# A change to a kernel

A Trainium2 kernel in raw Bass. Each change is traced through the code before it is run; then its result is given, and at the end why.

## The inputs

The reference program's inputs, by name, type and shape:

~~~text
L0_attn_hidden_states: float32 [2, 512, 256]
L0_attn_Wq: float32 [256, 256]
L0_attn_Wk: float32 [256, 256]
L0_attn_Wv: float32 [256, 256]
L0_attn_Wb: float32 [256, 16]
L0_attn_bb: float32 [16]
L0_attn_Wo: float32 [256, 256]
L0_ffn_gate_w: float32 [64, 256]
L0_ffn_w_gate: float32 [64, 96, 256]
L0_ffn_w_up: float32 [64, 96, 256]
L0_ffn_w_down: float32 [64, 256, 96]
L1_attn_Wq: float32 [256, 256]
L1_attn_bq: float32 [256]
L1_attn_Wk: float32 [256, 256]
L1_attn_bk: float32 [256]
L1_attn_Wv: float32 [256, 256]
L1_attn_bv: float32 [256]
L1_attn_Wo: float32 [256, 256]
L1_attn_bo: float32 [256]
L1_ffn_gate_w: float32 [8, 256]
L1_ffn_w1: float32 [8, 512, 256]
L1_ffn_w2: float32 [8, 256, 512]
L1_ffn_w3: float32 [8, 512, 256]
~~~

## The kernel

This version passes the check below. Parts that the changes do not touch are left out, as marked.

~~~python
from contextlib import ExitStack
import numpy as np
import concourse.bass as bass
from concourse import mybir
ALU = mybir.AluOpType
ACT = mybir.ActivationFunctionType
F32 = mybir.dt.float32
BF16 = mybir.dt.bfloat16
U32 = mybir.dt.uint32
I32 = mybir.dt.int32
AX = mybir.AxisListType
P = 128
N, D = 1024, 256
NT = N // P
KT = D // P
T = 512
H, HD = 16, 16
# ... lines 18 to 27 left out
SCALE = HD ** -0.5
EPS = 1e-5
E0, F0, K0 = 64, 96, 8
# ... lines 31 to 39 left out
def build_kernel(nc, a, out):
    with ExitStack() as ctx:
        def sb(name, shape, dt=F32):
            return ctx.enter_context(nc.sbuf_tensor(name, shape, dt))
        def sem(name):
            return ctx.enter_context(nc.semaphore(name))
        scores = ctx.enter_context(nc.psum_tensor("scores", [P, 2, 3 * 512], F32))
        misc = ctx.enter_context(nc.psum_tensor("misc", [P, 2, 512], F32))
        X = sb("X", [P, NT, D])
        xnT = sb("xnT", [P, KT, N])
# ... lines 50 to 56 left out
        identf = cf[:, 0:128]
# ... lines 58 to 60 left out
        onesf = cf[:, 1160:1161]
# ... lines 62 to 69 left out
        s_var, s_std, s_xn = sem("variance"), sem("std"), sem("xn_tile")
        s_tr, s_xnT = sem("transposed"), sem("xnT_quarter")
# ... lines 72 to 91 left out
            def link(ins):
                count[0] += 1
                ins.then_inc(s, 1)
                eng.wait_ge(s, count[0])
            return link
        def dve_norm(dve, link, n, xn, tiles=range(NT)):
            lo, hi = tiles.start, tiles.stop
            for t in tiles:
                ins = nc.vector.bn_stats(stats[:, t, :], X[:, t, :])
            link(ins)
            for t in tiles:
                ins = nc.vector.bn_aggr(mv[:, t, :], stats[:, t, :])
            ins.then_inc(s_var, 1)
            dve.wait_ge(s_std, n + 1)
            link(nc.vector.reciprocal(rstd[:, lo:hi], std[:, lo:hi]))
            for t in tiles:
                nc.vector.tensor_scalar(xn[:, t, :], X[:, t, :], mv[:, t, 0:1], rstd[:, t:t + 1],
                                        ALU.subtract, ALU.mult).then_inc(s_xn, 1)
        def act_std(act, n, tiles=range(NT)):
            lo, hi = tiles.start, tiles.stop
            act.wait_ge(s_var, n + 1)
            nc.scalar.activation(std[:, lo:hi], mv[:, lo:hi, 1], ACT.Sqrt, bias=eps[:, 0:1]).then_inc(s_std, 1)
        def pe_transposes(pe, n, src, ready, pairs=range(NT // 2)):
            for p in pairs:
                ready(p)
                if 4 * n + p - 1 > 0:
                    pe.wait_ge(s_xnT, 4 * n + p - 1)
                for k in range(KT):
                    for t in range(2):
                        c = (2 * k + t) * P
                        ins = nc.tensor.transpose(misc[:, p % 2, c:c + P],
                                                  src[:, 2 * p + t, k * P:(k + 1) * P], identf)
                ins.then_inc(s_tr, 1)
        def act_transposes(act, n, pairs=range(NT // 2)):
            for p in pairs:
                act.wait_ge(s_tr, 4 * n + p + 1)
                nc.scalar.copy(xnT[:, :, 2 * P * p:2 * P * (p + 1)],
                               misc[:, p % 2, :].rearrange("p (k n) -> p k n", k=KT)).then_inc(s_xnT, 1)
        def xn_ready(pe, l):
            return lambda p: pe.wait_ge(s_xn, NT * l + 2 * p + 2)
        with ExitStack() as att:
            def sba(name, shape, dt=F32):
                return att.enter_context(nc.sbuf_tensor(name, shape, dt))
# ... lines 135 to 222 left out
            with nc.Block() as block:
                @block.tensor
                def _(pe):
                    pe.wait_ge(s_w, 16 * 8)
                    pe_transposes(pe, 0, AO, xn_ready(pe, 0))
                    pe.wait_ge(s_xnT, 4)
                    def project(w):
                        c, (hg, b) = w % 2, unit(w // 2)
                        if w >= 3:
                            pe.wait_ge(s_rf, w)
                        for rot in range(2):
                            to = scores[:, w, rot * 512:rot * 512 + T] if w < 2 else misc[:, rot, :]
                            for k in range(KT):
                                ins = nc.tensor.matmul(to, wqk[:, 2 * c + rot, k, hg * P:(hg + 1) * P],
                                                       xnT[:, k, b * T:(b + 1) * T],
                                                       start=(k == 0), stop=(k == KT - 1))
                        ins.then_inc(s_pj, 1)
# ... lines 240 to 305 left out
                    def turn_g(u):
                        pe.wait_ge(s_ng, u + 1)
                        nc.tensor.transpose(scores[0:GH * NI, 1, 1024:1024 + P], ng[:], identf).then_inc(s_gt, 1)
# ... lines 309 to 326 left out
                    def join(u, q):
# ... lines 328 to 332 left out
                        for h in range(GH):
                            x = h * NI + it
                            if li == 1:
                                ins = nc.tensor.matmul(misc[0:64, 1, 64 * h:64 * h + 64], T1[64:128, q % 2, h, :],
                                                       XT[64:128, x, 64:128], start=True, stop=True)
                                continue
                            for lo, hi in PAIRS:
                                if lo.start == 0:
                                    nc.tensor.matmul(misc[hi, 1, 32 * h:32 * h + 32], turned[hi, :, x],
                                                     T1[hi, q % 2, h, 0:32], start=True, stop=True, skip_group_check=True,
                                                     tile_position=(hi.start, hi.start))
                                ins = nc.tensor.matmul(misc[lo, 1, 32 * h:32 * h + 32], T1[hi, q % 2, h, 0:32],
# ... lines 345 to 347 left out
                    def solve(u):
                        last = u + 1 == UNITS
                        for it in range(NI):
                            if it:
                                pe.wait_ge(s_uv, 4 * u + it)
                                for hh in range(2):
                                    for jt in range(it):
                                        for g in range(4):
                                            h = 4 * hh + g
                                            ins = nc.tensor.matmul(misc[32 * g:32 * g + 32, 0, hh * P:(hh + 1) * P],
# ... lines 358 to 364 left out
                                for hh in range(2):
                                    ins = nc.tensor.transpose(misc[:, 0, hh * P:(hh + 1) * P],
                                                              bankT[:, hh * P:(hh + 1) * P], identf)
                                ins.then_inc(s_st1, 1)
                            pe.wait_ge(s_r, 4 * u + it + 1)
                            for hh in range(2):
                                for g in range(4):
                                    h = 4 * hh + g
                                    ins = nc.tensor.matmul(misc[32 * g:32 * g + 32, 1, hh * P:(hh + 1) * P],
# ... lines 374 to 382 left out
                            for hh in range(2):
                                ins = nc.tensor.transpose(misc[:, 1, hh * P:(hh + 1) * P],
                                                          bankT[:, 256 + hh * P:256 + (hh + 1) * P], identf)
                            ins.then_inc(s_ut, 1)
                    def attend(u, hh):
                        pe.wait_ge(s_fa, use(1, u) + 4 * (hh + 1))
                        for jt in range(NI):
                            for g in range(4):
                                h, o = 4 * hh + g, OFF[jt]
                                ins = nc.tensor.matmul(misc[32 * g:32 * g + 32, hh, jt * P:T], U[:, jt, h, :],
                                                       Eu(u)[:, h, o:o + T - jt * P], start=(jt == 0),
                                                       stop=(jt == NI - 1), skip_group_check=True)
                        ins.then_inc(s_o, 1)
                    def turn_outputs(u, hh):
                        pe.wait_ge(s_oc, 2 * u + hh + 1)
                        for it in range(NI):
                            ins = nc.tensor.transpose(misc[:, hh, it * P:(it + 1) * P], bankT[:, it * P:(it + 1) * P], identf)
# ... lines 400 to 410 left out
                    project(2)
                    pe.wait_ge(s_mr, 2)
                    key_scores(0, [0, 1])
                    project(3)
                    key_scores(0, [2, 3, 4])
                    project(4)
                    key_scores(0, [5, 6, 7])
                    project(5)
                    project(6)
                    denominators(0)
                    project(7)
# ... lines 422 to 471 left out
                    pe_transposes(pe, 1, AO, lambda p: pe.wait_ge(s_ao, 2 * UNITS))
                    pe.wait_ge(s_xnT, 8)
                    pe.wait_ge(s_wol, 16)
                    for t in range(NT):
                        if t >= 2:
                            pe.wait_ge(s_xw, t - 1)
                        for k in range(KT):
                            ins = nc.tensor.matmul(misc[:, t % 2, 0:D], xnT[:, k, t * P:(t + 1) * P],
# ... lines 480 to 482 left out
                def _(dve):
# ... lines 484 to 487 left out
                    dve_norm(dve, link, 0, AO)
# ... lines 489 to 491 left out
                    def rotate_and_split(w):
                        dve.wait_ge(s_pj, w + 1)
                        a0, a1 = ropes[:, 0, :], ropes[:, 1, :]
                        straight, swapped = (scores[:, w, 0:T], scores[:, w, 512:512 + T]) if w < 2 else (misc[:, 0, :], misc[:, 1, :])
                        nc.vector.tensor_tensor(a0, straight, cosT, ALU.mult)
                        ins = nc.vector.tensor_tensor(a1, swapped, sinT, ALU.mult)
                        link(ins)
                        nc.vector.sem_inc(s_rf, 1)
                        link(nc.vector.tensor_tensor(a0, a0, a1, ALU.add))
# ... lines 501 to 510 left out
                    link(nc.vector.tensor_tensor(bcol, bcol, bb[:].unsqueeze(1).to_broadcast([P, NT, H]), ALU.add))
                    def maxima(u, m, slot):
                        c, h = m // 8, m % 8
                        dve.wait_ge(s_sa, 16 * u + m + 1)
                        nc.vector.tensor_reduce(bm[:, c, h, :],
                                                scores[:, slot, 0:WIDE].rearrange("p (a n) -> p a n", n=P),
                                                AX.X, ALU.max).then_inc(s_fd, 1)
# ... lines 518 to 520 left out
                        for it in range(NI):
                            first = ROWAT[it] // P
                            ins = nc.vector.tensor_reduce(
                                nm[:, c, :].rearrange("p (h i) -> p h i", i=NI)[:, :, it],
                                bm[:, c, :, first:first + it + 1], AX.X, ALU.max, negate=True)
# ... lines 526 to 549 left out
                    def scale(u):
# ... lines 551 to 557 left out
                        link(nc.vector.scalar_tensor_tensor(
                            out=ng[:].rearrange("p (h i) -> p h i", i=NI),
                            in0=den[:].rearrange("p (h i) -> p h i", i=NI), scalar=-1.0, in1=beta,
                            op0=ALU.mult, op1=ALU.mult))
# ... lines 562 to 569 left out
                    def invert(u):
                        link(nc.vector.tensor_tensor(
                            LB[:], LB[:], G[:].unsqueeze(1).to_broadcast([P, SB, SB]), ALU.mult))
                        Yc = Y[:].rearrange("p (c two) i -> p two c i", two=2)
                        done = {0: inverted[0], 1: inverted[0]}
                        for k in range(SB - 1):
# ... lines 576 to 578 left out
                            for x, n in parities:
# ... lines 580 to 582 left out
                                nc.vector.tensor_tensor(
                                    part, Yc[:, x, 0:n, k:k + 1].to_broadcast([P, n, w]),
                                    LB[:, k:k + 1, k + 1:SB].to_broadcast([P, n, w]), ALU.mult).then_inc(s_inv, 1)
                                inverted[0] += 1
                                products[x] = part, inverted[0]
                            for x, n in parities:
# ... lines 589 to 591 left out
                                nc.vector.tensor_tensor(below, below, part, ALU.add).then_inc(s_inv, 1)
# ... lines 593 to 599 left out
                    def scaled_sums(u, q):
# ... lines 601 to 605 left out
                        g_ = ng[:].rearrange("p (h i) -> p h i", i=NI)[:, :, it].unsqueeze(2)
                        for hi in (slice(64, 128),) if li else (PAIRS[0][1], PAIRS[1][1]):
                            ins = nc.vector.tensor_tensor(
                                T1[hi, q % 2, :, 0:n], misc[hi, 0, 0:GH * n].rearrange("p (h n) -> p h n", h=GH),
                                g_[hi].to_broadcast([hi.stop - hi.start, GH, n]), ALU.mult)
                        ins.then_inc(s_t1, 1)
                    def solved(u):
                        hg, b = unit(u)
                        for it in range(NI):
                            v = VB[:, b * NI + it, hg * P:(hg + 1) * P].rearrange("p (h d) -> p h d", d=HD)
                            g_ = ng[:].rearrange("p (h i) -> p h i", i=NI)[:, :, it].unsqueeze(2).to_broadcast([P, GH, HD])
                            r = R[:, :, 0:HD]
                            if it:
                                dve.wait_ge(s_s, 3 * u + it)
                                nc.vector.tensor_copy(bankT[:, 0:256], misc[:, 0, 0:256]).then_inc(s_sn, 1)
                                dve.wait_ge(s_st1, 3 * u + it)
                                link(nc.vector.tensor_tensor(
                                    r, misc[:, 0, 0:2 * P].rearrange("p (h d) -> p h d", d=32)[:, :, 0:HD], g_, ALU.mult))
                                nc.vector.tensor_tensor(r, r, v, ALU.add).then_inc(s_r, 1)
# ... lines 625 to 627 left out
                            nc.vector.tensor_copy(bankT[:, 256:512], misc[:, 1, 0:256]).then_inc(s_un, 1)
# ... lines 629 to 631 left out
                            nc.vector.tensor_copy(U[:, it, :, 0:HD],
                                                  misc[:, 1, 0:2 * P].rearrange("p (h d) -> p h d", d=32)[:, :, 0:HD]
                                                  ).then_inc(s_uv, 1)
                    def outputs(u):
                        hg, b = unit(u)
                        for hh in range(2):
                            dve.wait_ge(s_ot, 2 * u + hh + 1)
                            o4 = misc[:, hh, :].rearrange("p (i g d) -> p i g d", i=NI, g=4)
# ... lines 640 to 643 left out
                            nc.vector.tensor_tensor(
                                AO[:, b * NI:(b + 1) * NI, c:c + 4 * HD].rearrange("p i (g d) -> p i g d", g=4),
                                o4[:, :, :, 0:HD], rec[:].unsqueeze(3).to_broadcast([P, NI, 4, HD]),
                                ALU.mult).then_inc(s_ao, 1)
# ... lines 648 to 671 left out
                    for t in range(NT):
                        dve.wait_ge(s_wo, t + 1)
                        nc.vector.tensor_tensor(X[:, t, :], misc[:, t % 2, 0:D], X[:, t, :], ALU.add).then_inc(s_xw, 1)
                    dve.wait_ge(s_xw, NT)
                @block.scalar
                def _(act):
                    act.wait_ge(s_eps, 1)
                    act_std(act, 0)
                    act_transposes(act, 0)
                    for t in range(NT):
                        act.wait_ge(s_v, t + 1)
                        nc.scalar.copy(VB[:, t, :], misc[:, t % 2, 0:D + H]).then_inc(s_vc, 1)
                    def rows(u, c):
# ... lines 685 to 687 left out
                        nc.scalar.copy(mrow[:, c, :], scores[0:96, c, WIDE:WIDE + 64].bitcast(BF16)).then_inc(s_mr, 1)
                    def exps(u, c, h):
                        k = use(c, u) + h
                        act.wait_ge(s_sc, k + 1)
                        nc.scalar.activation(Eu(u)[:, h, :], scores[:, k % 2, 0:WIDE], ACT.Exp,
                                             scale=SCALE).then_inc(s_fa, 1)
                    def key_softmax(u):
# ... lines 695 to 699 left out
                        for s in range(2):
                            for it in range(NI):
                                to, of = diagonal_block(u, s, it)
                                nc.scalar.copy(to, of).then_inc(s_ga, 1)
                        act.wait_ge(s_den, u + 1)
                        nc.scalar.copy(bankD[:], scores[:, 1, 0:512]).then_inc(s_dc, 1)
                    def fill_XT(u, s):
                        rows = slice(SB * s, SB * (s + 1))
                        nc.scalar.copy(XT[rows, :, rows], turned[rows].rearrange("p i e -> p e i")).then_inc(s_xt, 1)
                    def joined(u, q):
# ... lines 710 to 713 left out
                        if li == 1:
                            ins = nc.scalar.copy(xt[0:64, :, 64:128],
                                                 misc[0:64, 1, :].rearrange("p (h n) -> p h n", h=GH))
                        else:
                            nc.scalar.copy(xr[32:64, :, 0:32],
                                           misc[32:64, 1, 0:256].rearrange("p (h n) -> p h n", h=GH))
                            for lo, hi in PAIRS:
                                ins = nc.scalar.copy(xt[lo, :, hi],
                                                     misc[lo, 1, 0:256].rearrange("p (h n) -> p h n", h=GH))
                        ins.then_inc(s_lv, 1)
                    def copy_outputs(u, hh):
# ... lines 725 to 727 left out
                        nc.scalar.copy(bankT[:], misc[:, hh, :]).then_inc(s_oc, 1)
# ... lines 729 to 760 left out
                    act_transposes(act, 1)
                @block.gpsimd
                def _(pool):
# ... lines 764 to 771 left out
                    pool.wait_ge(s_xn, NT)
# ... lines 773 to 795 left out
                def _(sp):
                    sp.dma_start(X[:], a["x"].rearrange("(t p) d -> p t d", p=P)).then_inc(s_x, 16)
# ... lines 798 to 843 left out
                    sp.dma_start(X[:], a["x"].rearrange("(t p) d -> p t d", p=P)).then_inc(s_x, 16)
        w13 = sb("w13", [P, E1, KT, 2 * F1])
        w2 = sb("w2", [P, E1, FT, D])
        w1 = sb("w_lin", [P, 4, KT, D])
        bias = sb("bias_lin", [P, 3, KT])
        bo = sb("bo", [P, D])
        s_lw = sem("lin_weights")
        ig = sb("gather_slots", [P, NT, K0], U32)
        w8 = sb("w8", [P, NT, K0])
        NG = 16
        s_gb = [sem(f"rows_moved{j}") for j in range(NG)]
        s_acc0 = sem("row_added")
        gb = sb("gb", [P, NG, D])
        def levels(j):
            return NT if j < K0 else 0
        def gather_at(g):
            return (g % NT, g // NT) if g < NG else ((g - NG) // (K0 - 2), 2 + (g - NG) % (K0 - 2))
        with ExitStack() as moe:
            def sbm(name, shape, dt=F32):
                return moe.enter_context(nc.sbuf_tensor(name, shape, dt))
            xn = sbm("xn_moe", [P, NT, D])
# ... lines 865 to 874 left out
            m8 = sbm("m8", [P, NT, K0])
            V8g = sbm("V8g", [P, NT, K0])
            V8s = sbm("V8s", [P, NT, K0])
            isc = sbm("scatter_slots", [P, NT, K0], U32)
# ... lines 879 to 885 left out
            yb = xnT[:].rearrange("p k n -> p (k n)").rearrange("p (y t d) -> p y t d", y=NY, t=2)
# ... lines 887 to 900 left out
            with nc.Block() as block:
                @block.tensor
                def _(pe):
                    pe_transposes(pe, 2, xn, xn_ready(pe, 1))
                    pe.wait_ge(s_xnT, 12)
                    pe.wait_ge(s_gw, 16)
                    for t in range(NT):
                        for k in range(KT):
                            ins = nc.tensor.matmul(scores[:, 0, t * E0:(t + 1) * E0], xnT[:, k, t * P:(t + 1) * P],
# ... lines 910 to 918 left out
                    def turn(j, i):
                        pe.wait_ge(s_lx[j], (i + 1) * 16)
                        for k in range(KT):
                            for t in range(2):
                                c = (2 * k + t) * P
                                ins = nc.tensor.transpose(misc[:, j % 2, c:c + P], xg[:, j, t, k * P:(k + 1) * P], identf)
                        ins.then_inc(s_t, 1)
# ... lines 926 to 932 left out
                    def turn_hidden(j, e):
                        pe.wait_ge(s_h, e + 1)
                        for t in range(2):
                            ins = nc.tensor.transpose(scores[0:F0, j % 2, 512 + t * P:512 + (t + 1) * P],
                                                      hid[:, j % 2, t, :], identf)
# ... lines 938 to 947 left out
                    def body(i, first, last):
                        for j in range(NB):
                            e = NB * i + j
                            if not (last and j == NB - 1):
                                turn((j + 1) % NB, i + (j + 1) // NB)
# ... lines 953 to 960 left out
                    turn(0, 0)
# ... lines 962 to 966 left out
                def _(dve):
                    link = chain(dve, s_dv2)
                    dve_norm(dve, link, 1, xn)
# ... lines 970 to 972 left out
                    link(nc.vector.tensor_reduce(mx[:], lg, AX.X, ALU.max))
                    nc.vector.tensor_tensor(pr[:], lg, mx[:].unsqueeze(2).to_broadcast(bc), ALU.subtract).then_inc(s_sub, 1)
                    dve.wait_ge(s_ex, 1)
                    link(nc.vector.tensor_reduce(mx[:], pr[:], AX.X, ALU.add))
                    link(nc.vector.reciprocal(mx[:], mx[:]))
                    link(nc.vector.tensor_tensor(pr[:], pr[:], mx[:].unsqueeze(2).to_broadcast(bc), ALU.mult))
# ... lines 979 to 988 left out
                    link(nc.vector.tensor_scalar(slot[:], rk, float(CAP), -1.0, ALU.min, ALU.add))
                    link(nc.vector.tensor_scalar(val[:], rk, float(CAP), None, ALU.is_le))
                    link(nc.vector.tensor_tensor(slot[:], slot[:], base0.unsqueeze(1).to_broadcast(bc), ALU.add))
                    link(nc.vector.tensor_scalar(slot[:], slot[:], -1.0, BIG, ALU.mult, ALU.add))
                    link(nc.vector.tensor_tensor(Vg[:], slot[:], selb[:], ALU.mult))
                    link(nc.vector.tensor_tensor(Vs[:], Vg[:], val[:], ALU.mult))
# ... lines 995 to 998 left out
                    nc.vector.tensor_scalar(isc[:], V8s[:], -1.0, BIG, ALU.mult, ALU.add).then_inc(s_idx, 1)
                    nc.vector.tensor_scalar(ig[:], V8g[:], -1.0, BIG, ALU.mult, ALU.add).then_inc(s_idx, 1)
                    link(nc.vector.tensor_tensor(pr[:], pr[:], val[:], ALU.mult))
                    for g in range(NT * K0):
                        t, k = g // K0, g % K0
                        if g >= 2:
                            dve.wait_ge(s_pk, g - 1)
                        nc.vector.scalar_tensor_tensor(
                            out=pick[:, g % 2, :], in0=Vg[:, t, :], scalar=V8g[:, t, k:k + 1], in1=pr[:, t, :],
                            op0=ALU.is_equal, op1=ALU.mult, accum_out=w8[:, t, k:k + 1]).then_inc(s_pk, 1)
                    dve.wait_ge(s_pk, NT * K0)
# ... lines 1010 to 1016 left out
                    def body(i, first, last):
                        for j in range(NB):
# ... lines 1019 to 1021 left out
                            nc.vector.tensor_tensor(hid[:, j % 2], sg[:, j % 2], up, ALU.mult).then_inc(s_h, 1)
# ... lines 1023 to 1031 left out
                def _(act):
                    act_std(act, 1)
                    act_transposes(act, 2)
                    act.wait_ge(s_sub, 1)
                    nc.scalar.activation(pr[:], pr[:], ACT.Exp).then_inc(s_ex, 1)
                    for i, name in enumerate(("wk1", "wv1", "wq1", "wo1")):
                        act.dma_start(w1[:, i], a[name].rearrange("(k p) n -> p k n", p=P)).then_inc(s_lw, 16)
                    for i, name in enumerate(("bk1", "bv1", "bq1")):
                        act.dma_start(bias[:, i, :], a[name].rearrange("(k p) -> p k", p=P),
                                     allow_slow_non_contiguous=True).then_inc(s_lw, 16)
                    act.dma_start(bo[:], a["bo1"].partition_broadcast(P)).then_inc(s_lw, 16)
# ... lines 1043 to 1045 left out
                    def copy_hidden(j, e):
                        act.wait_ge(s_th0, e + 1)
                        nc.scalar.copy(hT[:, j % 2, :], scores[0:F0, j % 2, 512:512 + CAP]).then_inc(s_hc0, 1)
                    def copy_rows(j, e):
                        act.wait_ge(s_t, e + 1)
                        nc.scalar.copy(xgT[:, j % 2].rearrange("p k n -> p (k n)"), misc[:, j % 2, :]).then_inc(s_xt0, 1)
# ... lines 1052 to 1065 left out
                def _(pool):
                    pool.wait_ge(s_idx, 2)
                    pool.wait_ge(s_zf, 16 * NZ)
                    for k in range(K0):
                        for t in range(NT):
                            pool.indirect_dma_start(
                                out=xbuf, out_offset=bass.IndirectOffsetOnAxis(ap=isc[:, t, k:k + 1], axis=0),
                                in_=xn[:, t, :], in_offset=None, bounds_check=E0 * CAP - 1,
                                oob_is_err=False).then_inc(s_gb[k], 16)
                    for j in range(NY):
                        pool.wait_ge(s_st[j], 16 * ((E0 - K0) // NY + (j == 0)))
                    for g in range(NG):
                        t, k = gather_at(g)
                        if g == NT:
                            pool.wait_ge(s_st[1], 16 * ((E0 - K0) // NY + 1))
                        rows = (E0 - K0 + 1 + k) * CAP
# ... lines 1082 to 1086 left out
                def _(sp):
# ... lines 1088 to 1091 left out
                    def load_rows(j, e):
                        if isinstance(e, int) and e < K0:
# ... lines 1094 to 1113 left out
                                load_weights((j // GE + NW - 2) % NW, NW * i + j // GE + NW - 2)
                            if not (first and j < 2):
                                store((j - 2) % NB, e - 2)
                    steps(sp.Fori, E0 // NB, body)
                    store(NB - 2, E0 - 2)
                    store(NB - 1, E0 - 1)
                    for j in range(NY):
                        sp.wait_ge(s_st[j], 16 * (E0 // NY))
        with ExitStack() as lin:
# ... lines 1123 to 1132 stand in the diff
                sem("lin_projected"), sem("lin_low"), sem("lin_phi"), sem("lin_context"),
                sem("lin_out"), sem("lin_added"), sem("lin_chain"))
            with nc.Block() as block:
                @block.gpsimd
                def _(pool):
                    for g in range(NG, NT * K0):
                        t, k = gather_at(g)
                        pool.wait_ge(s_acc0, g - NG + 1)
                        pool.indirect_dma_start(
                            out=gb[:, g % NG, :], out_offset=None, in_=ybuf,
                            in_offset=bass.IndirectOffsetOnAxis(ap=ig[:, t, k:k + 1], axis=0),
                            bounds_check=E0 * CAP - 1, oob_is_err=True).then_inc(s_gb[g % NG], 16)
# ... lines 1145 to 1187 stand in the diff
                    def add_gathered(g):
                        t, k = gather_at(g)
                        dve.wait_ge(s_gb[g % NG], 16 * (g // NG + 1 + levels(g % NG)))
                        if k:
# ... lines 1192 to 1242 stand in the diff
                return ffn.enter_context(nc.sbuf_tensor(name, shape, dt))
            xn = sbf("xn_ffn", [P, NT, D])
            gate1 = sbf("gate1", [P, KT, E1])
            bc = [P, NT, E1]
            pr = sbf("probs1", bc)
            mx = sbf("mx1", [P, NT])
            m8 = sbf("m81", bc)
            i8 = sbf("i81", bc, U32)
            f8 = sbf("f81", bc)
# ... lines 1252 to 1282 left out
            assert K1 * NT == NG
# ... lines 1284 to 1293 left out
            with nc.Block() as block:
                @block.sync
                def _(sp):
# ... lines 1297 to 1312 left out
                        body(t, t % 2)
                    with sp.Fori(2, TL // 2 - 1) as i:
                        body(2 * i, 0)
                        body(2 * i + 1, 1)
                    for t in range(TL - 3, TL):
                        body(t, t % 2)
                    store(TL - 1, (TL - 1) % 2)
                    sp.wait_ge(s_acc, NT * K1)
                    sp.dma_start(out.rearrange("(t p) d -> p t d", p=P), X[:]).then_inc(s_out, 16)
# ... lines 1322 to 1329 stand in the diff
                            ins = nc.tensor.matmul(misc[:, 0, t * E1:(t + 1) * E1], xnT[:, k, t * P:(t + 1) * P],
                                                   gate1[:, k, :], start=(k == 0), stop=(k == KT - 1))
                    ins.then_inc(s_lg, 1)
                    pe.wait_ge(s_sel, 1)
                    for q in range(NT):
                        nc.tensor.matmul(scores[:, 0, T:T + E1], onesb, selb[:, q, :], start=(q == 0), stop=(q == NT - 1))
                    for t in range(NT):
                        for q in range(t + 1):
# ... lines 1338 to 1343 left out
                    def turn_x(t, j):
# ... lines 1345 to 1350 left out
                        for k in range(KT):
                            ins = nc.tensor.transpose(misc[:, 1, k * P:(k + 1) * P], xg[:, j, k * P:(k + 1) * P], identf)
                        ins.then_inc(s_xt, 1)
                    def project(t, j, e, g, s):
                        for k in range(KT):
                            ins = nc.tensor.matmul(scores[:, j, g * F1:(g + 1) * F1], xgT[:, j, k, :],
                                                   w13[:, bass.ds(e, 1), k, g * F1:(g + 1) * F1].rearrange("p e n -> p (e n)"),
                                                   start=(k == 0), stop=(k == KT - 1))
                        ins.then_inc(s, 1)
                    def turn_h(t, j):
# ... lines 1361 to 1363 left out
                        for f in range(FT):
                            ins = nc.tensor.transpose(scores[:, j, 2 * F1 + f * P:2 * F1 + (f + 1) * P],
                                                      hid[:, j, f * P:(f + 1) * P], identf)
                        ins.then_inc(s_th, 1)
                    def down(t, j, e):
# ... lines 1369 to 1371 left out
                        for f in range(FT):
                            ins = nc.tensor.matmul(misc[:, 0, 0:D], hT[:, j, f * P:(f + 1) * P],
# ... lines 1374 to 1378 left out
                    def body(t, j):
# ... lines 1380 to 1385 left out
                        project(t, j, e, 0, s_g)
                        if not (isinstance(t, int) and t == 0):
                            turn_h(t - 1, 1 - j)
                        project(t, j, e, 1, s_u)
                        if not (isinstance(t, int) and t == 0):
                            down(t - 1, 1 - j, expert(t - 1))
                    turn_x(0, 0)
                    pairs_of_tiles(pe.Fori, body)
                    turn_h(TL - 1, (TL - 1) % 2)
# ... lines 1395 to 1402 stand in the diff
                        act.wait_ge(s_xt, t + 1)
                        if not (isinstance(t, int) and t < 2):
                            act.wait_ge(s_u, t - 1)
                        nc.scalar.copy(xgT[:, j].rearrange("p k n -> p (k n)"), misc[:, 1, 0:KT * P]).then_inc(s_xc, 1)
                    def body(t, j):
                        if not (isinstance(t, int) and t + 1 == TL):
                            copy_x(t + 1, 1 - j)
                        act.wait_ge(s_g, t + 1)
                        if not (isinstance(t, int) and t < 2):
                            act.wait_ge(s_h, t - 1)
                        nc.scalar.activation(sg[:, j, :], scores[:, j, 0:F1], ACT.Silu).then_inc(s_sl, 1)
                    copy_x(0, 0)
                    pairs_of_tiles(act.Fori, body)
# ... lines 1416 to 1422 stand in the diff
                    nc.vector.tensor_tensor(pr[:], lg, mx[:].unsqueeze(2).to_broadcast(bc), ALU.subtract).then_inc(s_sub, 1)
                    dve.wait_ge(s_ex, 1)
                    link(nc.vector.tensor_reduce(mx[:], pr[:], AX.X, ALU.add))
                    link(nc.vector.reciprocal(mx[:], mx[:]))
                    link(nc.vector.tensor_tensor(pr[:], pr[:], mx[:].unsqueeze(2).to_broadcast(bc), ALU.mult))
                    for t in range(NT):
                        ins = nc.vector.max(m8[:, t, :], pr[:, t, :])
                    link(ins)
# ... lines 1431 to 1434 left out
                    for k in range(K1):
                        ins = nc.vector.tensor_tensor(one[:, k], iota8.unsqueeze(1).to_broadcast(bc),
                                                      f8[:, :, k].unsqueeze(2).to_broadcast(bc), ALU.is_equal)
                    link(ins)
                    nc.vector.tensor_tensor(selb[:], one[:, 0], one[:, 1], ALU.add).then_inc(s_sel, 1)
                    link(nc.vector.tensor_tensor(den2[:], m8[:, :, 0], m8[:, :, 1], ALU.add))
                    link(nc.vector.reciprocal(den2[:], den2[:]))
                    link(nc.vector.tensor_tensor(wt[:], m8[:, :, 0:K1], den2[:].unsqueeze(2).to_broadcast([P, NT, K1]), ALU.mult))
# ... lines 1443 to 1445 left out
                    link(nc.vector.tensor_scalar(cnt[:], scores[:, 0, T:T + E1], float(CAP // P), None, ALU.mult))
                    link(nc.vector.tensor_tensor(over[:], cnt[:].unsqueeze(2).to_broadcast(sq),
                                                 steps_of.unsqueeze(1).to_broadcast(sq), ALU.is_gt))
                    link(nc.vector.tensor_reduce(tiles[:], over[:], AX.X, ALU.add))
                    link(nc.vector.tensor_tensor_scan(ends[:], onesf.to_broadcast([P, E1]), tiles[:], 0.0, ALU.mult, ALU.add))
                    link(nc.vector.tensor_tensor(first_slot[:], ends[:], tiles[:], ALU.subtract))
                    link(nc.vector.tensor_scalar(first_slot[:], first_slot[:], float(P), -1.0, ALU.mult, ALU.add))
                    rk = scores[:, 0, 0:NT * E1].rearrange("p (t e) -> p t e", e=E1)
                    link(nc.vector.tensor_tensor(pos[:], rk, first_slot[:].unsqueeze(1).to_broadcast(bc), ALU.add))
                    for k in range(K1):
                        ins = nc.vector.tensor_tensor(at_k[:, k], pos[:], one[:, k], ALU.mult)
                    link(ins)
                    link(nc.vector.tensor_reduce(slot_f[:], at_k[:], AX.X, ALU.add))
                    nc.vector.tensor_copy(slots[:], slot_f[:]).then_inc(s_sl1, 1)
                    link(nc.vector.tensor_scalar(cnt[:], ends[:], float(CAP), None, ALU.mult))
                    tq = [1, TL, E1]
                    link(nc.vector.tensor_tensor(past[:], base0[0:1, 0:TL].unsqueeze(2).to_broadcast(tq),
                                                 cnt[0:1, :].unsqueeze(1).to_broadcast(tq), ALU.is_ge))
                    link(nc.vector.tensor_reduce(owner_f[:], past[:], AX.X, ALU.add))
# ... lines 1465 to 1468 left out
                    def copy_y(t, j):
# ... lines 1470 to 1472 left out
                        nc.vector.tensor_copy(yb[:, j, :], misc[:, 0, 0:D]).then_inc(s_yc, 1)
                    def body(t, j):
# ... lines 1475 to 1478 left out
                        nc.vector.tensor_tensor(hid[:, j, :], sg[:, j, :], scores[:, j, F1:2 * F1], ALU.mult).then_inc(s_h, 1)
# ... lines 1480 to 1484 left out
                    for k in range(K1):
                        for t in range(NT):
                            dve.wait_ge(s_gb[k * NT + t], 16 * (NT * K0 // NG + 1 + levels(k * NT + t)))
                            if k:
                                dve.wait_ge(s_acc, t + 1)
                            nc.vector.scalar_tensor_tensor(out=X[:, t, :], in0=gb[:, k * NT + t, :], scalar=wt[:, t, k:k + 1],
                                                           in1=X[:, t, :], op0=ALU.mult, op1=ALU.add).then_inc(s_acc, 1)
                @block.gpsimd
                def _(pool):
                    pool.wait_ge(s_sl1, 1)
                    pool.wait_ge(s_zf1, 16 * NZ1)
                    for k in range(K1):
                        for t in range(NT):
                            pool.indirect_dma_start(
                                out=xs, out_offset=bass.IndirectOffsetOnAxis(ap=slots[:, k, t:t + 1], axis=0),
                                in_=xn[:, t, :], in_offset=None, bounds_check=TL * P - 1,
# ... lines 1501 to 1509 left out
def shape_constants():
    r = np.arange(P)
    half = HD // 2
    inv = (np.float32(1.0) / np.power(np.float32(10000.0), np.arange(half, dtype=np.float32) / np.float32(half))).astype(np.float32)
    ang = (np.arange(T, dtype=np.float32)[:, None] * inv[None, :]).astype(np.float32)
    cos, sin = np.cos(ang).astype(np.float32), np.sin(ang).astype(np.float32)
    d = r % HD
    C = cos[:, d % half].T
    S = np.where(d[:, None] < half, -1.0, 1.0) * sin[:, d % half].T
# ... lines 1519 to 1525 left out
    first = strict.copy()
# ... lines 1527 to 1529 left out
def kernel(**inputs):
# ... lines 1531 to 1536 left out
    data = {
# ... lines 1538 to 1540 left out
        "bb": g["L0_attn_bb"], "gate0": g["L0_ffn_gate_w"].T,
# ... lines 1542 to 1544 left out
        "wk1": g["L1_attn_Wk"].T, "wv1": g["L1_attn_Wv"].T, "wq1": g["L1_attn_Wq"].T, "wo1": g["L1_attn_Wo"].T,
        "bk1": g["L1_attn_bk"], "bv1": g["L1_attn_bv"], "bq1": g["L1_attn_bq"], "bo1": g["L1_attn_bo"],
        "gate1": g["L1_ffn_gate_w"].T,
# ... lines 1548 to 1560 left out
    return r.results[0]["out_0"].reshape(2, T, D)
~~~

## The check

Each version is built for the chip and then run in the instruction-level simulator with its race detector on. The run must end, and the outputs must be finite and agree with the reference within bounds. A version can fail by a data race, a semaphore race, a deadlock, NaN or inf, wrong values, a read of memory that it has not written, or a refusal by the build. The simulator fills memory that was never written with NaN and refuses most reads of bytes that still belong to an earlier tile.

## Change 1, to the kernel above

~~~diff
--- before.py
+++ after.py
@@ -1123,10 +1123,10 @@
             def sbl(name, shape, dt=F32):
                 return lin.enter_context(nc.sbuf_tensor(name, shape, dt))
             xn = sbl("xn_lin", [P, NT, D])
-            low = sbl("low", [P, 2, 2, T])
-            relu = sbl("relu", [P, 2, 2, T])
-            kv = sbl("kv", [P, 2, T])
-            cum = sbl("cum", [P, 2, T])
+            low = sbl("low", [P, 2, 2, D])
+            relu = sbl("relu", [P, 2, 2, D])
+            kv = sbl("kv", [P, 2, KT, P])
+            cum = sbl("cum", [P, 2, KT, P])
             ctxT = sbl("ctxT", [P, KT, N])
             s_re = sem("lin_relu")
             s_pr, s_lo, s_ph, s_cx, s_oo, s_xl, s_kvr = (
@@ -1145,43 +1145,55 @@
                 @block.tensor
                 def _(pe):
                     pe.wait_ge(s_lw, 16 * 8)
-                    for half in range(2):
-                        pe_transposes(pe, 3, xn, xn_ready(pe, 2), range(2 * half, 2 * half + 2))
-                        pe.wait_ge(s_xnT, 14 + 2 * half)
-                        for mt in range(KT):
-                            w = 2 * half + mt
-                            if w >= 2:
-                                pe.wait_ge(s_cx, w - 1)
-                            for c in range(3):
+                    def turn(t):
+                        pe.wait_ge(s_xn, NT * 2 + t + 1)
+                        if t:
+                            pe.wait_ge(s_xnT, 12 + t)
+                        for k in range(KT):
+                            ins = nc.tensor.transpose(misc[:, 0, k * P:(k + 1) * P], xn[:, t, k * P:(k + 1) * P], identf)
+                        ins.then_inc(s_tr, 1)
+                    def project(t):
+                        pe.wait_ge(s_xnT, 12 + t + 1)
+                        if t >= 2:
+                            pe.wait_ge(s_cx, t - 1)
+                        for c in (2, 0, 1):
+                            for mt in range(KT):
+                                b = (c * KT + mt) * P
                                 for k in range(KT):
-                                    ins = nc.tensor.matmul(scores[:, w % 2, c * T:(c + 1) * T],
-                                                           w1[:, c, k, mt * P:(mt + 1) * P],
-                                                           xnT[:, k, half * T:(half + 1) * T],
-                                                           start=(k == 0), stop=(k == KT - 1))
-                            ins.then_inc(s_pr, 1)
-                    for half in range(2):
-                        pe.wait_ge(s_cx, 2 * half + 2)
-                        for t in range(HT * half, HT * (half + 1)):
-                            if t >= 2:
-                                pe.wait_ge(s_xl, t - 1)
-                            for k in range(KT):
-                                ins = nc.tensor.matmul(misc[:, t % 2, 0:D], ctxT[:, k, t * P:(t + 1) * P], w1[:, 3, k, :],
-                                                       start=(k == 0), stop=(k == KT - 1))
-                            ins.then_inc(s_oo, 1)
+                                    ins = nc.tensor.matmul(scores[:, t % 2, b:b + P], w1[:, c, k, mt * P:(mt + 1) * P],
+                                                           xnT[:, k, t * P:(t + 1) * P], start=(k == 0), stop=(k == KT - 1))
+                        ins.then_inc(s_pr, 1)
+                    def out(t):
+                        pe.wait_ge(s_cx, t + 1)
+                        if t:
+                            pe.wait_ge(s_xl, t)
+                        for k in range(KT):
+                            ins = nc.tensor.matmul(misc[:, 1, 0:D], ctxT[:, k, t * P:(t + 1) * P], w1[:, 3, k, :],
+                                                   start=(k == 0), stop=(k == KT - 1))
+                        ins.then_inc(s_oo, 1)
+                    for t in range(NT):
+                        turn(t)
+                        project(t)
+                        out(t)
                 @block.scalar
                 def _(act):
-                    for half in range(2):
-                        act_std(act, 2 + half, range(HT * half, HT * (half + 1)))
-                        act_transposes(act, 3, range(2 * half, 2 * half + 2))
-                        for mt in range(KT):
-                            w, r = 2 * half + mt, mt
-                            act.wait_ge(s_pr, w + 1)
-                            for x, c in ((0, 0), (1, 2)):
-                                ins = nc.scalar.activation(relu[:, r, x, :], scores[:, r, c * T:(c + 1) * T], ACT.Relu,
+                    for t in range(NT):
+                        r = t % 2
+                        act_std(act, 2 + t, range(t, t + 1))
+                        act.wait_ge(s_tr, 12 + t + 1)
+                        nc.scalar.copy(xnT[:, :, t * P:(t + 1) * P],
+                                       misc[:, 0, 0:KT * P].rearrange("p (k n) -> p k n", k=KT)).then_inc(s_xnT, 1)
+                        act.wait_ge(s_pr, t + 1)
+                        if t >= 2:
+                            act.wait_ge(s_cx, t - 1)
+                        for x, c in ((0, 0), (1, 2)):
+                            for mt in range(KT):
+                                b = (c * KT + mt) * P
+                                ins = nc.scalar.activation(relu[:, r, x, mt * P:(mt + 1) * P], scores[:, r, b:b + P], ACT.Relu,
                                                            bias=bias[:, c, mt:mt + 1])
-                            ins.then_inc(s_re, 1)
-                            act.wait_ge(s_lo, w + 1)
-                            nc.scalar.activation(low[:, r], low[:, r], ACT.Exp).then_inc(s_ph, 1)
+                        ins.then_inc(s_re, 1)
+                        act.wait_ge(s_lo, t + 1)
+                        nc.scalar.activation(low[:, r], low[:, r], ACT.Exp).then_inc(s_ph, 1)
                 @block.vector
                 def _(dve):
                     link = chain(dve, s_kvr)
@@ -1192,51 +1204,60 @@
                             dve.wait_ge(s_acc0, g if k > 1 else g - NT + 1)
                         nc.vector.scalar_tensor_tensor(out=X[:, t, :], in0=gb[:, g % NG, :], scalar=w8[:, t, k:k + 1],
                                                        in1=X[:, t, :], op0=ALU.mult, op1=ALU.add).then_inc(s_acc0, 1)
-                    def gathered(t):
-                        for k in range(2, K0):
-                            add_gathered(NG + t * (K0 - 2) + k - 2)
-                    def window(half, mt):
-                        w, r = 2 * half + mt, mt
-                        dve.wait_ge(s_re, w + 1)
+                    def of_tile(t):
+                        return range(NG + t * (K0 - 2), NG + (t + 1) * (K0 - 2))
+                    def lowered(t):
+                        r = t % 2
+                        dve.wait_ge(s_pr, t + 1)
                         for x, c in ((0, 0), (1, 2)):
-                            ins = nc.vector.tensor_scalar(low[:, r, x, :], scores[:, r, c * T:(c + 1) * T],
-                                                          bias[:, c, mt:mt + 1], 0.0, ALU.add, ALU.min)
+                            for mt in range(KT):
+                                b = (c * KT + mt) * P
+                                ins = nc.vector.tensor_scalar(low[:, r, x, mt * P:(mt + 1) * P], scores[:, r, b:b + P],
+                                                              bias[:, c, mt:mt + 1], 0.0, ALU.add, ALU.min)
                         ins.then_inc(s_lo, 1)
-                        dve.wait_ge(s_ph, w + 1)
+                    def context(t):
+                        r = t % 2
+                        dve.wait_ge(s_re, t + 1)
+                        dve.wait_ge(s_ph, t + 1)
                         link(nc.vector.tensor_tensor(relu[:, r], relu[:, r], low[:, r], ALU.add))
-                        link(nc.vector.scalar_tensor_tensor(out=kv[:, r, :], in0=scores[:, r, T:2 * T],
-                                                            scalar=bias[:, 1, mt:mt + 1], in1=relu[:, r, 0, :],
-                                                            op0=ALU.add, op1=ALU.mult))
-                        link(nc.vector.tensor_tensor_scan(cum[:, r, :], onesf.to_broadcast([P, T]), kv[:, r, :],
-                                                          0.0, ALU.mult, ALU.add))
-                        nc.vector.scalar_tensor_tensor(out=ctxT[:, mt, half * T:(half + 1) * T], in0=cum[:, r, :],
-                                                       scalar=SCALE, in1=relu[:, r, 1, :], op0=ALU.mult,
-                                                       op1=ALU.mult).then_inc(s_cx, 1)
-                    def add_outputs(half):
-                        x = X[:, HT * half:HT * (half + 1), :]
-                        link(nc.vector.tensor_tensor(x, x, bo[:].unsqueeze(1).to_broadcast([P, HT, D]), ALU.add))
-                        for t in range(HT * half, HT * (half + 1)):
-                            dve.wait_ge(s_oo, t + 1)
-                            nc.vector.tensor_tensor(X[:, t, :], misc[:, t % 2, 0:D], X[:, t, :], ALU.add).then_inc(s_xl, 1)
+                        for mt in range(KT):
+                            b = (KT + mt) * P
+                            ins = nc.vector.scalar_tensor_tensor(out=kv[:, r, mt, :], in0=scores[:, r, b:b + P],
+                                                                 scalar=bias[:, 1, mt:mt + 1],
+                                                                 in1=relu[:, r, 0, mt * P:(mt + 1) * P],
+                                                                 op0=ALU.add, op1=ALU.mult)
+                        link(ins)
+                        for mt in range(KT):
+                            ins = nc.vector.tensor_tensor_scan(cum[:, r, mt, :], onesf.to_broadcast([P, P]), kv[:, r, mt, :],
+                                                               cum[:, 1 - r, mt, P - 1:P] if t % HT else 0.0,
+                                                               ALU.mult, ALU.add)
+                        link(ins)
+                        nc.vector.scalar_tensor_tensor(out=ctxT[:, :, t * P:(t + 1) * P], in0=cum[:, r],
+                                                       scalar=SCALE, in1=relu[:, r, 1, :].rearrange("p (m n) -> p m n", m=KT),
+                                                       op0=ALU.mult, op1=ALU.mult).then_inc(s_cx, 1)
+                    def add_output(t):
+                        dve.wait_ge(s_oo, t + 1)
+                        nc.vector.tensor_tensor(X[:, t, :], misc[:, 1, 0:D], X[:, t, :], ALU.add).then_inc(s_xl, 1)
                     for g in range(NG):
                         add_gathered(g)
-                    for t in range(HT):
-                        gathered(t)
-                    dve.wait_ge(s_acc0, NG + HT * (K0 - 2))
+                    for g in of_tile(0):
+                        add_gathered(g)
                     dve.wait_ge(s_lw, 16 * 8)
-                    dve_norm(dve, link, 2, xn, range(HT))
-                    gathered(HT)
-                    gathered(HT + 1)
-                    window(0, 0)
-                    gathered(HT + 2)
-                    window(0, 1)
-                    gathered(HT + 3)
-                    dve.wait_ge(s_acc0, NT * K0)
-                    dve_norm(dve, link, 3, xn, range(HT, NT))
-                    window(1, 0)
-                    window(1, 1)
-                    add_outputs(0)
-                    add_outputs(1)
+                    for t in range(NT):
+                        dve.wait_ge(s_acc0, NG + (t + 1) * (K0 - 2))
+                        dve_norm(dve, link, 2 + t, xn, range(t, t + 1))
+                        dve.wait_ge(s_xn, NT * 2 + t + 1)
+                        link(nc.vector.tensor_tensor(X[:, t, :], X[:, t, :], bo[:], ALU.add))
+                        ahead = of_tile(t + 1) if t + 1 < NT else ()
+                        for g in ahead[:2]:
+                            add_gathered(g)
+                        lowered(t)
+                        for g in ahead[2:-3]:
+                            add_gathered(g)
+                        context(t)
+                        for g in ahead[-3:]:
+                            add_gathered(g)
+                        add_output(t)
                     dve.wait_ge(s_xl, NT)
         with ExitStack() as ffn:
             def sbf(name, shape, dt=F32):
@@ -1322,8 +1343,8 @@
                     sp.wait_ge(s_out, 16)
                 @block.tensor
                 def _(pe):
-                    pe_transposes(pe, 4, xn, xn_ready(pe, 3))
-                    pe.wait_ge(s_xnT, 20)
+                    pe_transposes(pe, 5, xn, xn_ready(pe, 3))
+                    pe.wait_ge(s_xnT, 24)
                     pe.wait_ge(s_gw, 16)
                     for t in range(NT):
                         for k in range(KT):
@@ -1395,8 +1416,8 @@
                     down(TL - 1, (TL - 1) % 2, expert(TL - 1))
                 @block.scalar
                 def _(act):
-                    act_std(act, 4)
-                    act_transposes(act, 4)
+                    act_std(act, 10)
+                    act_transposes(act, 5)
                     act.wait_ge(s_sub, 1)
                     nc.scalar.activation(pr[:], pr[:], ACT.Exp).then_inc(s_ex, 1)
                     def copy_x(t, j):
@@ -1416,7 +1437,7 @@
                 @block.vector
                 def _(dve):
                     link = chain(dve, s_lnk)
-                    dve_norm(dve, link, 4, xn)
+                    dve_norm(dve, link, 10, xn)
                     dve.wait_ge(s_lg, 1)
                     lg = misc[:, 0, 0:NT * E1].rearrange("p (t e) -> p t e", e=E1)
                     link(nc.vector.tensor_reduce(mx[:], lg, AX.X, ALU.max))
~~~

### Trace

1. Hunks in order.
 - Buffers: `low`, `relu` become [P,2,2,256]; `kv`, `cum` become [P,2,KT,128].
 - PE: per-tile `turn(t)` (misc bank 0), `project(t)` (scores slot t%2, columns 0..767), `out(t)` (misc bank 1); semaphores s_xn, s_xnT, s_tr, s_cx, s_pr, s_xl, s_oo.
 - ACT: per-tile std, xnT copy, four Relu activations, Exp; s_var, s_std, s_tr, s_xnT, s_pr, s_cx, s_re, s_lo, s_ph.
 - DVE: `window` splits into `lowered` and `context`; the scan is carried across tiles; the bias and output adds go per tile.
 - FFN: the transpose index 4 becomes 5, the wait 20 becomes 24, the norm index 4 becomes 10.

2. Space and shapes. Per partition `low` and `relu` go from 8 KiB to 4 KiB each, and `kv` and `cum` from 4 KiB to 2 KiB each, so the total shrinks. For c=2, mt=1, b = 5*128 = 640 and the end is 768, inside the 1536 columns of a slot. Slot banks: c=0 and c=1 fill columns 0..511 (the first bank), c=2 fills 512..767 (the second). Every matmul output of 128 columns stays in one bank.

3. Does `start=(k == 0)` of one group damage another in the same bank? Groups run one after another: k=0, k=1, then the next (c, mt). The Trainium skill's PSUM page says the start flag clears bits over the whole bank but not data. A finished group is never added to again, so its sums survive.

4. Transpose counts. Rounds 0, 1 and 2 leave s_tr and s_xnT at 12. `turn(0)` waits s_xn 17, the first tile of this norm; `turn(4)` waits s_xnT 16, which is copy 3; `turn(7)` waits 19. ACT waits s_tr 13+t, and `project(t)` waits s_xnT 13+t. Both end at 20. In the FFN, `pe_transposes(pe, 5, ...)` starts with a wait of 19, its p=2 waits 21 (the first new copy), and 24 is the end. ACT waits 21+p for s_tr. These agree.

5. Norm counts. s_var and s_std stand at 2 after two norms; tile t uses n = 2+t, so the waits run from 3 to 10, and the FFN's n=10 waits 11. s_xn reaches 24 after the eight tiles, and `xn_ready(pe, 3)` starts at 26. Each of these semaphores is raised only by compute instructions of one engine, so a wait has one possible meaning.

6. Gathers. `of_tile(t)` is six indices from 16+6t. `ahead` splits as [0,1], [2], [3,4,5], in order. Before norm t, s_acc0 must be 16+6(t+1); all those adds precede it: tile 0 gives 22, tile 7 gives 64. Pool's gather g waits only for add g-16, already ahead of add g on DVE. No cycle arises here.

7. Could the three-engine loop lock? At t=0: norm 0 raises s_var 3, ACT gives s_std 3, DVE writes xn, PE turns, ACT copies, PE projects, s_pr 1. `lowered(0)` gives s_lo 1; ACT gives s_re 1 before it and s_ph 1 after it. `context(0)` gives s_cx 1, `out(0)` gives s_oo 1, and `add_output(0)` gives s_xl 1. At t=4, `project` waits s_cx 3, long met; t=7 waits 6. `out(t)` precedes `turn(t+1)`, yet norm t+1 needs nothing from PE. It progresses.

8. Is the scan carry sound? At t=1 the initial value is `cum[:, 0, mt, 127:128]`, written by the linked scan of t=0. At t=0 and t=4 it is 0.0, assuming HT is 4 (its definition is left out); four tiles are one sequence of T=512. The pointer operand is an SBUF [P,1] column, and the Trainium skill's VectorE page lists `tensor_tensor_scan` among instructions with a pointer scalar. All operands start at partition 0. Overwriting cum slot 0 at t=2 follows the linked scan of t=1 and `add_output(0)`, whose s_oo descends from s_cx 1.

9. X and slot reuse. `X[:, t, :] + bo` follows the wait s_xn 17+t, so the xn read of X is done; it is linked before `add_output`. ACT rewrites relu slot r at t=2 after s_cx 1, when the last reader of t=0 has finished. DVE rewrites low slot r after the linked add of t-2, which had waited for s_ph. PE rewrites scores slot r after s_cx t-1, which covers DVE directly and ACT through s_re. misc bank 1 is rewritten after s_xl t. These hold.

10. What did the removed wait in `window` do? The old code opened with `dve.wait_ge(s_re, w + 1)` before `tensor_scalar(low..., scores...)`. So ACT's Relu reads of scores had finished before DVE read the same columns. The new `lowered(t)` opens with `dve.wait_ge(s_pr, t + 1)` only; the s_re wait has moved to `context(t)`.

11. Is ACT ordered against `lowered` some other way? ACT does `act.wait_ge(s_pr, t + 1)`, then for t>=2 `s_cx` t-1, then reads `scores[:, r, b:b + P]` for b = 0, 128, 512, 640. DVE reads exactly b = 0, 128, 512, 640 of the same slot, over all 128 partitions. At t=0 both are released by s_pr 1. DVE's preceding work is the bias add and two gather adds, neither of which waits on s_re. ACT's next wait on DVE is `s_lo`, after its Relu reads. At t=4 the s_cx 3 wait is already met. So neither side's reads precede the other's on any printed edge, in either bank.

12. Are two reads harmless? The data are only read, so no value race exists by address. The Trainium skill's PSUM page says otherwise for banks: ScalarE read with VectorE read on the same bank and quadrant, same bytes or disjoint, raised `PSUM_COLLISION` on every execute, with wrong data in the readers. So the access pair is a bank conflict unless a semaphore separates the two, and the separating one was moved. Whether the detector reports read against read is not shown by the code; the check does count a PSUM bank conflict.

13. Other bank pairs. `context` reads c=1 in bank 0 of the slot after s_re and s_ph, so ACT is past it. PE's `turn(t)` is in misc bank 0 while DVE's `add_output` reads bank 1. `project(t+1)` is in the other slot. Only `lowered` against the Relu reads is open.

14. Weighing: counts, carries, slot reuse and shapes all close. The one fault is the unordered ACT and DVE reading of the same scores banks, first possible at t=0 and repeated for every tile. The forecast is a PSUM bank conflict reported as a race; the remaining doubt is whether read against read is flagged.

Verdict before the run: it fails with a data race (chance of passing: 24 in 100).

### Result

The version failed with a data race.

~~~text
PsumBankConflict: PSUM bank conflict (core 0): Activation READ(scores) and the earlier DVE READ(scores) both use PSUM bank 0, partitions 0-31, and nothing orders them: the earlier instruction is DVE instruction #1230 and engine Activation is only synchronized with DVE instructions through #1225.
Prior Instruction I-8157 : DVE TensorScalarPtr out=[dt.float32@low_set+128:[[1024, 128], [1, 128]]] in=[dt.float32@scores_set+128:[[3072, 128], [1, 128]], dt.float32@bias_lin_set+1:[[6, 128], [1, 1]], 0] op0=AluOpType.add reverse0=False op1=AluOpType.min reverse1=False apply_transpose=False is_tensor_scalar_addr=False is_scalar_tensor_tensor=False is_tensor_tensor_scan=False negate_second_output=False 
Current Instruction I-7988 : ACT Activation wait:S[lin_projected]>=1 out=[dt.float32@relu_set:[[1024, 128], [1, 128]]] in=[dt.float32@scores_set:[[3072, 128], [1, 128]], dt.float32@bias_lin_set:[[6, 128], [1, 1]], 1, 0] func=ActivationFunctionType.Relu 
~~~

## Trying a fix

Steps 10 to 12 found this. Activation I-7988, released by `lin_projected`>=1, is the first Relu of t=0; DVE I-8157, at scores offset 128, is `lowered(0)` for c=0, mt=1. Waiting on `s_re` in `lowered` restores the missing order in bank 0 and in every other shared bank.

~~~diff
--- before.py
+++ after.py
@@ -1209,5 +1209,5 @@
                     def lowered(t):
                         r = t % 2
-                        dve.wait_ge(s_pr, t + 1)
+                        dve.wait_ge(s_re, t + 1)
                         for x, c in ((0, 0), (1, 2)):
                             for mt in range(KT):
~~~

`s_re` rises on the last of the four Relu reads, and ACT has waited for `s_pr` before them, so `lowered` follows both the reads and PE's writes. No cycle forms: for t>=2 the Relus need `s_cx` t-1, already raised, and Exp's wait on `s_lo` comes after `s_re`. The later wait in `context` is merely redundant. No count or space changes; the remaining risk is a second fault in the carried scan or the per-tile order. Chance of passing: 88 in 100.

The patched version passed the check.

The pass confirms the cause and the forecast; the patched version was not run on a chip. The patch cures the fault: `lowered(t)` now reads the scores only after the last of ACT's four Relus. It gives up any overlap of those two sets of reads, even where they use different banks. The per-tile pipeline stays. The second wait on `s_re`, in `context(t)`, could go, but that was not run.

## Why change 1 failed

The Trainium skill's PSUM page gives the rule: ScalarE and VectorE accesses to one bank and quadrant collide, reads included. Before the change, `window` opened with `dve.wait_ge(s_re, w + 1)`, which kept DVE off the scores until ACT had finished its Relu reads of that window. If the two reads overlap on a chip, that page gives a `PSUM_COLLISION` error and mostly wrong data in the readers (this version was not run there).

The trace in hindsight. The forecast before the first run was right. Steps 10 and 11 decided it. Step 7 is false where it says "norm t+1 needs nothing from PE": DVE reaches norm t+1 only after `add_output(t)`, which does `dve.wait_ge(s_oo, t + 1)`, a PE increment. Progress still holds, because `out(t)` needs only s_cx t+1 and s_xl t, both given earlier. Step 7's "ACT gives s_re 1 before it" holds only of ACT's own order, ahead of its wait on s_lo: in the failing version nothing puts s_re 1 before DVE's s_lo 1, which is the gap that step 11 finds. In the patched version the new wait makes it true. Step 8 assumed HT is 4 from a left-out line. Step 12's doubt is settled: the detector reports a read against a read. The counts in steps 2, 4, 5 and 6 recompute correctly, and the patched version's run showed no second fault.

To carry over. When a change splits a step or moves a wait later, check whether that wait kept two engines apart on one PSUM bank and 32-partition quadrant, even if both only read, since waiting on the producer's semaphore alone does not order its two readers against each other.
